# A change to a kernel

A Trainium2 kernel in raw Bass. Each change is traced through the code before it is run; then its result is given, and at the end why.

## The inputs

From the reference program:

~~~python
kernel_name = 'mk_prb_d1_jaxref_r8_7fb352'
~~~

The reference program's inputs, by name, type and shape:

~~~text
L0_attn_x: float32 [4, 1024, 128]
L0_attn_ln1_w: float32 [128]
L0_attn_ln1_b: float32 [128]
L0_attn_wqkv_w: float32 [128, 384]
L0_attn_wg_w: float32 [128, 128]
L0_attn_wo_w: float32 [128, 128]
L0_attn_gn_w: float32 [2]
L0_attn_gn_b: float32 [2]
L0_attn_ln2_w: float32 [128]
L0_attn_ln2_b: float32 [128]
L0_attn_w1_w: float32 [128, 128]
L0_attn_w1_b: float32 [128]
L0_attn_w2_w: float32 [128, 128]
L0_attn_w2_b: float32 [128]
L0_ffn_Wfc_s: float32 [128, 512]
L0_ffn_bfc_s: float32 [512]
L0_ffn_Wproj_s: float32 [512, 128]
L0_ffn_bproj_s: float32 [128]
L0_ffn_Wr: float32 [128, 8]
L0_ffn_Wfc: float32 [8, 128, 512]
L0_ffn_bfc: float32 [8, 512]
L0_ffn_Wproj: float32 [8, 512, 128]
L0_ffn_bproj: float32 [8, 128]
~~~

## The kernel

This version passes the check below. Parts that the changes do not touch are left out, as marked.

~~~python
from contextlib import ExitStack
import numpy as np
import concourse.bass as bass
from concourse import mybir
ALU = mybir.AluOpType
# ... lines 6 to 11 stand in the diff
TILES = B * S // P
GROUPS = TILES // 4
TB = S // P
NH, HD, ROT = 2, 64, 32
E, HID = 8, 512
HC = HID // P
EPS = 1e-5
# ... lines 19 to 24 stand in the diff
    inv_freq = (f4(1.0) / np.power(f4(10000.0), half / f4(ROT))).astype(f4)
    t = np.arange(S, dtype=f4)
    freqs = np.repeat((t[:, None] * inv_freq).astype(f4), 2, axis=-1).astype(np.float64)
    base = ((half + 0.4 * ROT) / (1.4 * ROT)).astype(np.float64)
    scale = base[None, :] ** ((t.astype(np.float64) - S // 2) / 512.0)[:, None]
    scale = np.concatenate((scale, scale), axis=-1)
    sign = np.where(np.arange(ROT) % 2 == 0, -1.0, 1.0)
    cos, sin = np.cos(freqs), np.sin(freqs) * sign
    both = lambda a: np.stack([a * scale, a / scale], 1)
# ... lines 34 to 54 left out
def pipeline(eng, outer, inner, stages):
    longest = max(lag for lag, _ in stages)
    filled = (longest + 1) // inner + 1
    def step(o, i):
        for lag, fn in stages:
            oo, ii = o + (i - lag) // inner, (i - lag) % inner
            if not isinstance(oo, int) or 0 <= oo < outer:
                fn(oo, ii)
    for o in range(filled):
        for i in range(inner):
            step(o, i)
    if outer - filled == 1:
        filled, o = outer, outer - 1
        for i in range(inner):
            step(o, i)
    if filled < outer:
        with eng.Fori(filled, outer) as o:
            for i in range(inner):
                step(o, i)
    for i in range(longest):
        step(outer, i)
def groups(eng, stages):
    pipeline(eng, 1, GROUPS, [(lag, lambda o, i, fn=fn: fn(i)) for lag, fn in stages])
def by_group(fn):
    return lambda b, u: fn(2 * b + u // 4) if u % 4 == 3 else None
def by_sequence(fn):
    return lambda b, u: fn(b) if u == TB - 1 else None
def wait(eng, sem, n):
    if not isinstance(n, int) or n > 0:
        eng.wait_ge(sem, n)
def build(nc, a, const, cols, out):
    with ExitStack() as ctx:
        def sb(name, shape, dt=F32):
            return ctx.enter_context(nc.sbuf_tensor(name, shape, dt))
        def sem(name):
            return ctx.enter_context(nc.semaphore(name))
        bank = [ctx.enter_context(nc.psum_tensor(f"bank{i}", [P, 512], F32)) for i in range(2)]
        pair = ctx.enter_context(nc.psum_tensor("bank2_3", [P, 2, 512], F32))
        bank += [pair[:, 0, :], pair[:, 1, :]]
        bank += [ctx.enter_context(nc.psum_tensor(f"bank{i}", [P, 512], F32)) for i in range(4, 8)]
        slots_x = nc.dram_tensor("slots_x", (RT * P, D), F32, kind="Internal").ap()
        slots_y = nc.dram_tensor("slots_y", (RT * P, D), F32, kind="Internal").ap()
        cst = sb("cst", [P, const.shape[1]])
        C = {k: cst[:, lo:hi] for k, (lo, hi) in cols.items()}
        ident, ones = C["ident"], C["ones"]
        ropec = C["ropec"].rearrange("p (t s d) -> p t s d", t=TB, s=2)
        ropes = C["ropes"].rearrange("p (t s d) -> p t s d", t=TB, s=2)
        decq = C["decq"].rearrange("p (t n) -> p t n", t=TB)
        deck = C["deck"].rearrange("p (t h) -> p t h", t=TB)
        w_in = sb("w_in", [P, 384])
        wg = sb("wg", [P, D])
        wo, w1, w2 = sb("wo", [P, D]), sb("w1", [P, D]), sb("w2", [P, D])
# ... lines 107 to 113 stand in the diff
        out_bias = sb("out_bias", [P, D])
        gn_rows = sb("gn_rows", [NH, 2])
        gn = sb("gn", [P, 2])
        R_FC, R_FCS, R_L1W, R_L1B, R_L2W, R_L2B, R_W1B = 0, 32, 36, 37, 38, 39, 40
        N_ROWS = 41
        x_all = sb("x_all", [P, TILES, D])
        xn_all = sb("xn_all", [P, TILES, D])
        xnT = sb("xnT", [P, TILES * P])
        hT = sb("hT", [P, TILES * P])
        gate_all = sb("gate_all", [P, TILES * P])
        y2_all = gate_all[:, :].rearrange("p (t d) -> p t d", d=D)
        ret_all = sb("ret_all", [P, TILES * P])
        stats = sb("stats", [P, 4, 4, 6])
        mv = sb("mv", [P, 4, 4, 2])
        ve = sb("ve", [P, 4, 4])
        ra, rb, rc = sb("ra", [P, 4, 4]), sb("rb", [P, 4, 4]), sb("rc", [P, 4])
# ... lines 130 to 141 stand in the diff
        qk = work[:, 1536:3584].rearrange("p (r n) -> p r n", r=8)
        rt1_r, rt2_r = sb("rt1", [P, 2, 2, NH, ROT]), sb("rt2", [P, 2, 2, NH, ROT])
        kT = work[:, 3584:4096].rearrange("p (r n) -> p r n", r=4)
        vd = hr[:, :, :, :].rearrange("p r u n -> p (r u) n")
        qT = tr[:, :, :].rearrange("p r (u n) -> p (r u) n", n=P)
        stm = ys[:, :, :, :].rearrange("p r (u h) n -> p (r u) h n", h=NH)
        rs = sb("rs", [P, 4, D])
        yg = sb("yg", [P, 4, 2, D])
        ob = wfc[:, 3072:4096].rearrange("p (r u n) -> p r u n", r=2, u=4)
        lg = sb("lg", [P, TILES, E])
        oh1, oh2 = sb("oh1", [P, TILES, E]), sb("oh2", [P, TILES, E])
        spare = ret_all[:, :]
# ... lines 154 to 172 stand in the diff
            fc_ready gs_done proj_ready acc_done xs_in0 xs_in1 xt_ready xt_copied h_ready hs_copied ht2_ready hb_done gelu_done y_ready
            ys_done st_done0 st_done1 roped vd_done qkt_ready st_ready state_ready o_ready gath0 gath1 gath2 gath3 combined gsum_ready
# ... lines 175 to 181 stand in the diff
        out_d = out.rearrange("b (t p) d -> p (b t) d", p=P)
        one_row = lambda v: v.rearrange("(o n) -> o n", o=1)
        @block.sync
        def _(sp):
            def sp_wait(sem, n):
                wait(sp, sem, n)
                if not isinstance(n, int):
                    sp.sem_inc(s["sp_passed"], 1)
            def load_x(k):
                sp.dma_start(x_all[:, 4 * k:4 * k + 4, :], x_d[:, 4 * k:4 * k + 4, :]).then_inc(s[f"x_in{k}"], 16)
            load_x(0)
            late = cols["ropec"][0]
            sp.dma_start(cst[:, 0:late], const[:, 0:late]).then_inc(s["cst_in"], 16)
            for k in range(1, GROUPS):
                load_x(k)
            for i, v in enumerate((a["L0_attn_ln1_w"], a["L0_attn_ln1_b"], a["L0_attn_ln2_w"], a["L0_attn_ln2_b"], a["L0_attn_w1_b"])):
                sp.dma_start(rows[R_L1W + i:R_L1W + i + 1, :], one_row(v)).then_inc(s["vec_in"], 16)
            sp.dma_start(rows[R_FC:R_FC + E * HC, :], a["L0_ffn_bfc"].rearrange("e (c p) -> (e c) p", p=P)).then_inc(s["vec_in"], 16)
            sp.dma_start(rows[R_FCS:R_FCS + HC, :], a["L0_ffn_bfc_s"].rearrange("(c p) -> c p", p=P)).then_inc(s["vec_in"], 16)
            sp.dma_start(out_rows[0:1, :], one_row(a["L0_attn_w2_b"])).then_inc(s["vec_in"], 16)
            sp.dma_start(out_rows[1:2, :], one_row(a["L0_ffn_bproj_s"])).then_inc(s["vec_in"], 16)
            sp.dma_start(gn_rows[:, 0:1], a["L0_attn_gn_w"].rearrange("(n o) -> n o", o=1)).then_inc(s["vec_in"], 16)
            sp.dma_start(gn_rows[:, 1:2], a["L0_attn_gn_b"].rearrange("(n o) -> n o", o=1)).then_inc(s["vec_in"], 16)
            sp.dma_start(wr[:, :], a["L0_ffn_Wr"]).then_inc(s["wr_in"], 16)
            for k in range(GROUPS):
                sp.wait_ge(s["xn_done"], k + 1)
                sp.dma_start(xn_all[:, 4 * k:4 * k + 4, :], xr[:, k % 2, :, :]).then_inc(s[f"xn_kept{k}"], 16)
            sp.wait_ge(s["zero_in"], 1)
            sp.dma_start(slots_x.rearrange("(p q n) d -> p q (n d)", p=P, n=2), zeros[:, :].unsqueeze(1).broadcast_to([P, RT // 2, 256])).then_inc(s["zeroed"], 16)
# ... lines 211 to 227 stand in the diff
            def store_slots(o, i):
                done, n, q = 8 * o + 4 * i + 4, 16 * o, 2 * o + i
                sp_wait(s["ys_done"], done)
                sp_wait(s[f"st_done{i}"], n)
                sp.dma_start(slots_y.rearrange("(q u p) d -> q p u d", u=4, p=P)[bass.ds(q, 1)].rearrange("q p u d -> p (q u) d"), ys[:, i, :, :]).then_inc(s[f"st_done{i}"], 16)
            sp.wait_ge(s["scattered"], 16 * 2 * TILES)
            sp.wait_ge(s["proj_ready"], GROUPS)
            pipeline(sp, BLOCKS // 2, 2, [(0, load_slots), (2, store_slots)])
            def store_out(o, i):
# ... lines 237 to 239 left out
                sp.dma_start(out_d[:, bass.ds(t, 4), :], ob[:, i, :, :]).then_inc(s[f"out_done{i}"], 16)
            pipeline(sp, B, 2, [(0, store_out)])
            sp.wait_ge(s["out_done0"], 16 * B)
            sp.wait_ge(s["out_done1"], 16 * B)
        @block.tensor
        def _(pe):
# ... lines 246 to 249 left out
            pe.matmul(bank[6][:, D:D + 2], C["heads"][0:NH, :], gn_rows[:, :], start=True, stop=True).then_inc(s["pre_pe"], 1)
            pe.wait_ge(s["wr_in"], 16)
            def p1_transpose(k):
                i = k % 2
                pe.wait_ge(s["xn_done"], k + 1)
                wait(pe, s["ht_done"], k - 1)
                for u in range(4):
                    pe.transpose(bank[i][:, u * P:(u + 1) * P], xr[:, i, u, :], ident)
                for u in range(4):
                    last = pe.transpose(bank[2 + i][:, u * P:(u + 1) * P], hr[:, i, u, :], ident)
                last.then_inc(s["tr_ready"], 1)
            def p1_logits(k):
                pe.wait_ge(s["xnt_done"], k + 1)
                for u in range(4):
                    at = 4 * k + u
                    last = pe.matmul(bank[4][:, at * E:(at + 1) * E], xnT[:, at * P:(at + 1) * P], wr[:, :], start=True, stop=True)
                last.then_inc(s["lg_ready"], 1)
            groups(pe, [(0, p1_transpose), (1, p1_logits)])
            def ranks():
# ... lines 269 to 328 stand in the diff
            def take(n):
                wait(pe, s[f"drained{n}"], used[n])
                used[n] += 1
            def project(b, u):
                k = TB * b + u
                take(0)
                pe.matmul(bank[0][:, 0:384], hT[:, k * P:(k + 1) * P], w_in[:, :], start=True, stop=True).then_inc(s["qkv_ready"], 1)
            def qk_transpose(b, u):
                k = TB * b + u
                pe.wait_ge(s["roped"], k + 1)
                take(1)
                for j in range(2):
                    last = pe.transpose(bank[1][:, j * P:(j + 1) * P], qk[:, u % 8, j * P:(j + 1) * P], ident)
                last.then_inc(s["qkt_ready"], 1)
            def scores(b, u):
# ... lines 344 to 346 left out
                for h in range(NH):
                    hp = slice(h * HD, (h + 1) * HD)
                    last = pe.matmul(pair[:, h, 0:P], kT[hp, u % 4, :], qT[hp, u % 8, :], start=True, stop=True)
                last.then_inc(s["st_ready"], 1)
                pe.wait_ge(s["vd_done"], k + 1)
                take(4)
                pe.matmul(bank[4][:, 0:D], qk[:, u % 8, P:2 * P], vd[:, u % 8, :], start=(u == 0), stop=True, skip_group_check=True).then_inc(s["state_ready"], 1)
            def outputs(b, u):
                k = TB * b + u
                pe.wait_ge(s["drained2"], k + 1)
                wait(pe, s["drained4"], k)
# ... lines 358 to 360 left out
                for h in range(NH):
                    hp = slice(h * HD, (h + 1) * HD)
                    last = pe.matmul(bank[5][hp, 0:P], vd[:, u % 8, hp], stm[:, u % 4, h, :], start=(u == 0), stop=True, skip_group_check=True)
                last.then_inc(s["o_ready"], 1)
# ... lines 365 to 368 left out
            def wo_mm(k):
                pe.wait_ge(s["yt_done"], k + 1)
                take(6)
                for v in range(4):
                    last = pe.matmul(bank[6][:, v * P:(v + 1) * P], yT[:, k % 2, v * P:(v + 1) * P], wo[:, :], start=True, stop=True)
                last.then_inc(s["wo_ready"], 1)
            def z_transpose(k):
                pe.wait_ge(s["z0_done"], k + 1)
                take(6)
                for v in range(4):
                    last = pe.transpose(bank[6][:, v * P:(v + 1) * P], xr[:, k % 2, v, :], ident)
                last.then_inc(s["t2_ready"], 1)
            def w1_mm(k):
# ... lines 382 to 402 stand in the diff
            act.activation(vec[:, 0:N_ROWS], bank[5][:, 0:N_ROWS], ACT.Copy)
            act.activation(out_bias[:, :], bank[6][:, 0:D], ACT.Copy)
            act.activation(gn[:, :], bank[6][:, D:D + 2], ACT.Copy).then_inc(s["pre_act"], 1)
            act.wait_ge(s["pre_act"], 1)
            def p1_copy(k):
                act.wait_ge(s["tr_ready"], k + 1)
                act.activation(xnT[:, k * 512:(k + 1) * 512], bank[k % 2][:, :], ACT.Copy).then_inc(s["xnt_done"], 1)
                act.activation(hT[:, k * 512:(k + 1) * 512], bank[2 + k % 2][:, :], ACT.Identity, bias=vec[:, R_L1B:R_L1B + 1], scale=vec[:, R_L1W:R_L1W + 1]).then_inc(s["ht_done"], 1)
# ... lines 411 to 442 stand in the diff
                k = TB * b + u
                act.wait_ge(s["qkv_ready"], k + 1)
                wait(act, s["roped"], k - 3)
                wait(act, s["vd_done"], k - 3)
                act.activation(raw[:, u % 4, :], bank[0][:, 0:384], ACT.Copy).then_inc(s["drained0"], 1)
            def kt_copy(b, u):
                k = TB * b + u
                act.wait_ge(s["qkt_ready"], k + 1)
                wait(act, s["o_ready"], k - 7)
                wait(act, s["st_ready"], k - 3)
                act.activation(qT[:, u % 8, :], bank[1][:, 0:P], ACT.Copy)
                act.activation(kT[:, u % 4, :], bank[1][:, P:2 * P], ACT.Copy).then_inc(s["drained1"], 1)
            def r_copy(b, u):
                k = TB * b + u
                act.wait_ge(s["state_ready"], k + 1)
                wait(act, s["o_ready"], k - 2)
                for h in range(NH):
                    hp = slice(h * HD, (h + 1) * HD)
                    last = act.activation(rs[hp, u % 4, hp], bank[4][hp, hp], ACT.Copy)
                last.then_inc(s["drained4"], 1)
            def norm_first(b):
                act.wait_ge(s["drained5"], TB * (b + 1))
                wait(act, s["gsq_ready"], b)
                act.activation(squares[:, 0, :], ret_all[:, b * S:(b + 1) * S], ACT.Copy, accum_out=gsum[:, b:b + 1]).then_inc(s["gsum_ready"], 1)
            def norm_second(b):
                act.wait_ge(s["gmean_ready"], b + 1)
                act.activation(squares[:, 1, :], ret_all[:, b * S:(b + 1) * S], ACT.Square, bias=gnm[:, b:b + 1], accum_out=gsq[:, b:b + 1]).then_inc(s["gsq_ready"], 1)
            def yn(k):
                act.wait_ge(s["gac_ready"], k // 2 + 1)
                wait(act, s["yt_done"], k - 1)
                act.activation(yn_r[:, k % 2, :], ret_all[:, k * 512:(k + 1) * 512], ACT.Identity,
                               bias=gnc[:, k // 2:k // 2 + 1], scale=gna[:, k // 2:k // 2 + 1]).then_inc(s["yn_done"], 1)
            def z_copy(k):
                act.wait_ge(s["t2_ready"], k + 1)
                wait(act, s["m1_ready"], k - 1)
                act.activation(zT[:, k % 2, :], bank[6][:, :], ACT.Identity, bias=vec[:, R_L2B:R_L2B + 1], scale=vec[:, R_L2W:R_L2W + 1]).then_inc(s["drained6"], 1)
            def ffn_gelu(k):
# ... lines 480 to 491 stand in the diff
            pool.memset(rs[:, :, :], 0.0).then_inc(s["rs_zero"], 1)
            pool.wait_ge(s["cst_in"], 16)
            chain = [0]
            def link(ins):
                chain[0] += 1
                ins.then_inc(s["link_p"], 1)
                pool.wait_ge(s["link_p"], chain[0])
            def rsqrt(k):
                i = k % 4
                pool.wait_ge(s["ve_ready"], k + 1)
                wait(pool, s["xn_done"], k - 3)
# ... lines 503 to 507 left out
                pool.tensor_tensor(rb[:, i, :], rb[:, i, :], ra[:, i, :], ALU.mult).then_inc(s["r_ready"], 1)
            groups(pool, [(0, rsqrt)])
            pool.wait_ge(s["idx_ready"], 1)
# ... lines 511 to 529 left out
            for t in range(TILES):
# ... lines 531 to 533 left out
                for j, idx in enumerate((idx1, idx2)):
                    pool.indirect_dma_start(out=yg[:, t % 4, j, :], out_offset=None, in_=slots_y,
                                            in_offset=bass.IndirectOffsetOnAxis(ap=idx[:, t:t + 1], axis=0)).then_inc(s[f"gath{t % 4}"], 16)
# ... lines 537 to 539 left out
                pool.tensor_tensor(vd[:, t % 8, :].rearrange("p (h d) -> p h d", h=NH), raw[:, t % 4, 256:384].rearrange("p (h d) -> p h d", h=NH),
                                   deck[:, u, :].unsqueeze(2).broadcast_to([P, NH, HD]), ALU.mult).then_inc(s["vd_done"], 1)
# ... lines 542 to 545 left out
        def _(dve):
            chain = [0]
            def link(ins):
                chain[0] += 1
                ins.then_inc(s["link_v"], 1)
                dve.wait_ge(s["link_v"], chain[0])
            def moments(x4, i, k, stat, aggr, ready):
                for u in range(4):
                    last = dve.bn_stats(stats[:, i, u, :], x4(u))
                last.then_inc(s[stat], 1)
                dve.wait_ge(s[stat], k + 1)
                for u in range(4):
                    last = dve.bn_aggr(mv[:, i, u, :], stats[:, i, u, :])
                last.then_inc(s[aggr], 1)
                dve.wait_ge(s[aggr], k + 1)
                dve.tensor_scalar(ve[:, i, :], mv[:, i, :, 1], EPS, None, ALU.add).then_inc(s[ready], 1)
# ... lines 562 to 564 left out
            def p1_norm(k):
# ... lines 566 to 568 left out
                wait(dve, s["tr_ready"], k - 1)
                for r, ring in ((ra, xr), (rb, hr)):
                    for u in range(4):
                        last = dve.tensor_scalar(ring[:, k % 2, u, :], x_all[:, 4 * k + u, :], mv[:, k % 4, u, 0:1], r[:, k % 4, u:u + 1], ALU.subtract, ALU.mult)
                last.then_inc(s["xn_done"], 1)
            groups(dve, [(0, p1_moments), (2, p1_norm)])
            em8 = C["em8"].unsqueeze(1).broadcast_to([P, TILES, E])
            wide = lambda m: m[:, :].unsqueeze(2).broadcast_to([P, TILES, E])
# ... lines 577 to 588 left out
            dve.tensor_tensor(ta[:, :, :], oh1[:, :, :], oh2[:, :, :], ALU.add).then_inc(s["mask_ready"], 1)
            dve.tensor_tensor(dd[:, :], m2[:, :], m1[:, :], ALU.subtract).then_inc(s["dd_ready"], 1)
# ... lines 591 to 593 left out
            link(dve.tensor_tensor_scan(flat(cum), C["ones"], flat(tot), 0.0, ALU.mult, ALU.add))
# ... lines 595 to 601 left out
            link(dve.tensor_tensor_scan(endp[:, :], C["ones"][:, 0:E], pad[:, :], 0.0, ALU.mult, ALU.add))
            link(dve.tensor_tensor(pad[:, :], endp[:, :], pad[:, :], ALU.subtract))
            link(dve.tensor_tensor(adj[:, :], pad[:, :], adj[:, :], ALU.subtract))
            link(dve.tensor_tensor(posn[:, :, :], cum[:, :, :], tot[:, :, :], ALU.subtract))
            link(dve.tensor_tensor(posn[:, :, :], posn[:, :, :], adj[:, :].unsqueeze(2).broadcast_to([P, E, TILES]), ALU.add))
            link(dve.tensor_tensor(posn[:, :, :], posn[:, :, :], by_e(bank[5][:, 0:256].rearrange("p (t e) -> p t e", e=E)), ALU.add))
            for oh, idx in ((oh1, idx1), (oh2, idx2)):
                link(dve.tensor_tensor(tb[:, :, :], oh[:, :, :], posn[:, :, :].rearrange("p e t -> p t e"), ALU.mult))
                link(dve.tensor_reduce(im[:, :], tb[:, :, :], AX.X, ALU.add))
                last = dve.tensor_copy(idx[:, :], im[:, :])
# ... lines 612 to 657 stand in the diff
                k = o - 1
                n, g, r = xnT[:, bass.ds(512 * k, 512)], gate_all[:, bass.ds(512 * k, 512)], tr[:, 0, :]
                part = tr[:, 0, (i - 2) % 4 * P:((i - 2) % 4 + 1) * P]
                f = (
                    lambda: dve.scalar_tensor_tensor(n, n, 2.0, n, ALU.add, ALU.mult),
                    lambda: dve.tensor_scalar(r, n, 2.0, None, ALU.add),
                    *[lambda: dve.reciprocal(part, part)] * 4,
                    lambda: dve.tensor_tensor(n, n, r, ALU.mult),
                    lambda: dve.tensor_tensor(g, g, n, ALU.mult),
                )[i]
                dve.wait_ge(s["mish_steps"], 8 * k + i + 1)
# ... lines 669 to 675 stand in the diff
                wait(dve, s["state_ready"], k - 7)
                src = raw[:, u % 4, 0:256].rearrange("p (s h d) -> p s h d", s=2, h=NH)
                dst = qk[:, u % 8, :].rearrange("p (s h d) -> p s h d", s=2, h=NH)
                rt1, rt2 = rt1_r[:, u % 2], rt2_r[:, u % 2]
                wait(dve, s["roped"], k - 1)
                over = lambda m, n: m.unsqueeze(2).broadcast_to([P, 2, NH, n])
                dve.tensor_tensor(rt1[:, :, :, :], src[:, :, :, 0:ROT], over(ropec[:, u, :, :], ROT), ALU.mult)
                dve.tensor_tensor(rt2[:, :, :, 0::2], src[:, :, :, 1:ROT:2], over(ropes[:, u, :, 0::2], ROT // 2), ALU.mult)
                dve.tensor_tensor(rt2[:, :, :, 1::2], src[:, :, :, 0:ROT:2], over(ropes[:, u, :, 1::2], ROT // 2), ALU.mult).then_inc(s["rot_parts"], 1)
                dve.tensor_copy(dst[:, :, :, ROT:HD], src[:, :, :, ROT:HD])
                dve.wait_ge(s["rot_parts"], k + 1)
                dve.tensor_tensor(dst[:, :, :, 0:ROT], rt1[:, :, :, :], rt2[:, :, :, :], ALU.add).then_inc(s["roped"], 1)
            def mask(b, u):
                k = TB * b + u
                dve.wait_ge(s["st_ready"], k + 1)
                wait(dve, s["o_ready"], k - 3)
                dve.tensor_tensor(stm[:, u % 4, :, :], pair[:, :, 0:P],
                                  C["causal"].unsqueeze(1).broadcast_to([P, NH, P]), ALU.mult).then_inc(s["drained2"], 1)
            def ret_out(b, u):
                k = TB * b + u
                dve.wait_ge(s["o_ready"], k + 1)
                dve.tensor_tensor(ret_all[:, k * P:(k + 1) * P], bank[5][:, 0:P], decq[:, u, :], ALU.mult).then_inc(s["drained5"], 1)
            def combine(b, u):
# ... lines 699 to 701 left out
                for j, g in enumerate((g1, g2)):
                    dve.scalar_tensor_tensor(x1, yg[:, u % 4, j, :], g[:, bass.ds(k, 1)], x1, ALU.mult, ALU.add).then_inc(s["part_sums" if j == 0 else "combined"], 1)
                    if j == 0:
                        dve.wait_ge(s["part_sums"], k + 1)
            def norm_mean(b):
                dve.wait_ge(s["gtot_ready"], b + 1)
                dve.tensor_scalar(gnm[:, b:b + 1], bank[7][:, 0:1], -1.0 / (S * HD), None, ALU.mult).then_inc(s["gmean_ready"], 1)
                dve.wait_ge(s["gmean_ready"], b + 1)
                dve.sem_inc(s["drained7"], 1)
            def norm_var(b):
                dve.wait_ge(s["gtot2_ready"], b + 1)
                dve.tensor_scalar(gva[:, b:b + 1], bank[7][:, 0:1], 1.0 / (S * HD), EPS, ALU.mult, ALU.add).then_inc(s["gve_ready"], 1)
                dve.wait_ge(s["gve_ready"], b + 1)
                dve.sem_inc(s["drained7"], 1)
            def norm_scale(b):
                dve.wait_ge(s["gr_ready"], b + 1)
                dve.tensor_tensor(gna[:, b:b + 1], gvb[:, b:b + 1], gn[:, 0:1], ALU.mult).then_inc(s["gna_ready"], 1)
                dve.wait_ge(s["gna_ready"], b + 1)
                dve.scalar_tensor_tensor(gnc[:, b:b + 1], gnm[:, b:b + 1], gna[:, b:b + 1], gn[:, 1:2], ALU.mult, ALU.add).then_inc(s["gac_ready"], 1)
            def y_mul(k):
                dve.wait_ge(s["yn_done"], k + 1)
                wait(dve, s["wo_ready"], k - 1)
                dve.tensor_tensor(yT[:, k % 2, :], yn_r[:, k % 2, :], gate_all[:, k * 512:(k + 1) * 512], ALU.mult).then_inc(s["yt_done"], 1)
            def y2(k):
                y4 = y2_all[:, 4 * k:4 * k + 4, :]
                dve.wait_ge(s["wo_ready"], k + 1)
                dve.tensor_tensor(y4, bank[6][:, :].rearrange("p (t d) -> p t d", t=4), xn_all[:, 4 * k:4 * k + 4, :], ALU.add).then_inc(s["drained6"], 1)
                dve.wait_ge(s["drained6"], 2 * k + 1)
                moments(lambda v: y2_all[:, 4 * k + v, :], k % 2, k, "st2", "ag2", "ve2_ready")
            def z0(k):
                dve.wait_ge(s["r2_ready"], k + 1)
                for v in range(4):
                    last = dve.tensor_scalar(xr[:, k % 2, v, :], y2_all[:, 4 * k + v, :], mv[:, k % 2, v, 0:1], ra[:, k % 2, v:v + 1], ALU.subtract, ALU.mult)
                last.then_inc(s["z0_done"], 1)
                x4 = x_all[:, 4 * k:4 * k + 4, :]
                dve.tensor_tensor(x4, x4, y2_all[:, 4 * k:4 * k + 4, :], ALU.add).then_inc(s["xy_done"], 1)
# ... lines 738 to 743 left out
                dve.sem_inc(s["drained7"], 1)
# ... lines 745 to 769 left out
~~~

## The check

Each version is built for the chip and then run in the instruction-level simulator with its race detector on. The run must end, and the outputs must be finite and agree with the reference within bounds. A version can fail by a data race, a semaphore race, a deadlock, NaN or inf, wrong values, a read of memory that it has not written, or a refusal by the build. The simulator fills memory that was never written with NaN and refuses most reads of bytes that still belong to an earlier tile.

## Change 1, to the kernel above

~~~diff
--- before.py
+++ after.py
@@ -6,6 +6,7 @@
 ACT = mybir.ActivationFunctionType
 AX = mybir.AxisListType
 F32 = mybir.dt.float32
+F16 = mybir.dt.float16
 I32 = mybir.dt.int32
 P = 128
 B, S, D = 4, 1024, 128
@@ -19,6 +20,8 @@
 BLOCKS = TILES * 2 // 4 + 2
 RT = 4 * BLOCKS
 NBH = B * NH
+XS = 4096.0
+TOP = 14
 def constants():
     f4 = np.float32
     half = np.arange(0, ROT, 2, dtype=f4)
@@ -107,7 +110,12 @@
         wr = sb("wr", [P, E])
         wfc_s, wproj_s = sb("wfc_s", [P, HID]), sb("wproj_s", [P, HC, D])
         wfc, wproj = sb("wfc", [P, E * HID]), sb("wproj", [P, E * HC * D])
-        bproj = sb("bproj", [E, D])
+        bproj = sb("bproj", [P, E * D])
+        wfc16 = wfc[:, :].bitcast(F16).rearrange("p (s n) -> p s n", s=2)
+        amax, scale, inverse = sb("amax", [P, 1]), sb("scale", [P, 1]), sb("inverse", [P, 1])
+        amax_row, exponent = sb("amax_row", [1, 1]), sb("exponent", [P, 1], I32)
+        bias16 = sb("bias16", [P, E * HC])
+        gelu_scale = sb("gelu_scale", [P, 1])
         rows = sb("rows", [48, P])
         vec = sb("vec", [P, 48])
         out_rows = sb("out_rows", [2, D])
@@ -130,12 +138,12 @@
         xr, hr = sb("xr", [P, 2, 4, D]), sb("hr", [P, 2, 4, D])
         tr = sb("tr", [P, 2, 512])
         work = sb("work", [P, 4096])
+        wfc32 = ret_all[:, :]
         gs = work[:, :].rearrange("p (r c n) -> p r c n", r=2, c=HC)
         xin = work[:, 0:1024].rearrange("p (r u n) -> p r u n", r=2, u=4)
-        hs = work[:, 1024:2048].rearrange("p (r n) -> p r n", r=2)
-        hb = work[:, 2048:3072].rearrange("p (r n) -> p r n", r=2)
-        gt = work[:, 3072:4096].rearrange("p (r n) -> p r n", r=2)
-        xts = sb("xts", [P, 2, P])
+        hb = work[:, 1024:3072].rearrange("p (r n) -> p r n", r=4)
+        x16 = xr[:, :, :, :].rearrange("p r u n -> p (r u n)").bitcast(F16).rearrange("p (s r n) -> p s r n", s=2, r=2)
+        xh, xl = x16[:, 0], x16[:, 1]
         ys = sb("ys", [P, 2, 4, D])
         zeros = sb("zeros", [P, 256])
         raw = work[:, 0:1536].rearrange("p (r n) -> p r n", r=4)
@@ -154,19 +162,17 @@
         ta, tb = (spare[:, j * 256:(j + 1) * 256].rearrange("p (t e) -> p t e", e=E) for j in range(2))
         m1, m2, im = sb("m1", [P, TILES]), sb("m2", [P, TILES]), sb("im", [P, TILES])
         dd, g1, g2 = sb("dd", [P, TILES]), sb("g1", [P, TILES]), sb("g2", [P, TILES])
-        gate = sb("gate", [P, TILES, E])
         tot, cum, posn = (spare[:, j * 256:(j + 1) * 256].rearrange("p (e t) -> p e t", e=E) for j in range(2, 5))
         cnt, pad, endp, adj = (sb(n, [P, E]) for n in ("cnt", "pad", "endp", "adj"))
         cnti = sb("cnti", [P, E], I32)
         idx1, idx2 = sb("idx1", [P, TILES], I32), sb("idx2", [P, TILES], I32)
         ended = ret_all[0:1, 1280:1280 + RT * E].rearrange("p (j e) -> p j e", e=E)
         tile_e = sb("tile_e", [1, RT])
-        off_w, off_b = sb("off_w", [1, RT], I32), sb("off_b", [1, RT], I32)
+        off_w, off_b, off_y = (sb(n, [1, RT], I32) for n in ("off_w", "off_b", "off_y"))
         gsum, gsq, gnm, gva, gvb, gna, gnc = (sb(n, [P, B]) for n in ("gsum", "gsq", "gnm", "gva", "gvb", "gna", "gnc"))
         squares = wproj[:, 0:2048].rearrange("p (r n) -> p r n", r=2)
         yn_r = wproj[:, 2048:3072].rearrange("p (r n) -> p r n", r=2)
         yT, zT, aT = (wfc[:, j * 1024:(j + 1) * 1024].rearrange("p (r n) -> p r n", r=2) for j in range(3))
-        gT = sb("gT", [E, 2, 512])
         names = """x_in2 xn_kept2 x_in3 xn_kept3 x_in4 xn_kept4 x_in5 xn_kept5 x_in6 xn_kept6 x_in7 xn_kept7
             tables_in cst_in vec_in win_in wr_in wshared_in wexp_in watt_in zero_in x_in0 x_in1 xn_kept0 xn_kept1 zeroed pre_pe pre_act ve_ready r_ready
             xn_done tr_ready xnt_done ht_done lg_ready link_v link_p mask_ready rank_ready dd_ready ex_ready idx_ready off_ready scattered
@@ -175,7 +181,8 @@
             gtot_ready gmean_ready gsq_ready gtot2_ready gve_ready gr_ready gac_ready mish_exp rsq sp_passed stats_landed st1 ag1 st2 ag2
             bias_done rot_parts part_sums xy_done yn_done tg_ready wo_ready ve2_ready r2_ready z0_done t2_ready m1_ready m2_ready fin_ready
             out_done0 out_done1 clamped const drained0 drained1 drained2 drained4 drained5 drained6 drained7 g_kept g_ready gna_ready
-            mish_steps qkv_ready rs_zero yt_done""".split()
+            mish_steps temps_free amax_ready amaxt_ready arow_ready abc_ready scale_ready high_done low_done split_done xh_done xl_done
+            qkv_ready rs_zero yt_done""".split()
         s = {n: sem(n) for n in names}
         block = ctx.enter_context(nc.Block())
         x_d = a["L0_attn_x"].rearrange("b (t p) d -> p (b t) d", p=P)
@@ -211,17 +218,18 @@
             sp.dma_start(wfc_s[:, :], a["L0_ffn_Wfc_s"]).then_inc(s["wshared_in"], 16)
             sp.dma_start(wproj_s[:, :, :], a["L0_ffn_Wproj_s"].rearrange("(c p) d -> p c d", p=P)).then_inc(s["wshared_in"], 16)
             sp.dma_start(wg[:, :], a["L0_attn_wg_w"]).then_inc(s["wshared_in"], 16)
-            sp.dma_start(wfc[:, :].rearrange("p (e n) -> p e n", e=E), a["L0_ffn_Wfc"].rearrange("e p n -> p e n")).then_inc(s["wexp_in"], 16)
-            sp.dma_start(wproj[:, :].rearrange("p (e c d) -> p e c d", e=E, c=HC), a["L0_ffn_Wproj"].rearrange("e (c p) d -> p e c d", p=P)).then_inc(s["wexp_in"], 16)
+            sp.dma_start(wproj[:, :].rearrange("p (e c d) -> p e c d", e=E, c=HC), a["L0_ffn_Wproj"].rearrange("e (c p) d -> p e c d", p=P)).then_inc(s["watt_in"], 16)
+            sp.wait_ge(s["temps_free"], 1)
+            sp.dma_start(wfc32.rearrange("p (e n) -> p e n", e=E), a["L0_ffn_Wfc"].rearrange("e p n -> p e n")).then_inc(s["wexp_in"], 16)
+            sp.dma_start(bproj[:, :], one_row(a["L0_ffn_bproj"].rearrange("e d -> (e d)")).broadcast_to([P, E * D])).then_inc(s["watt_in"], 16)
             for h in range(NH):
                 sp.dma_start(w_in[:, :].rearrange("p (s h d) -> p s h d", s=3, h=NH)[:, :, h, :],
                              a["L0_attn_wqkv_w"].rearrange("p (h s d) -> p s h d", h=NH, s=3)[:, :, h, :]).then_inc(s["win_in"], 16)
             sp.dma_start(cst[:, late:], const[:, late:]).then_inc(s["tables_in"], 16)
             for w, v in ((wo, "wo"), (w1, "w1"), (w2, "w2")):
                 sp.dma_start(w[:, :], a[f"L0_attn_{v}_w"]).then_inc(s["watt_in"], 16)
-            sp.dma_start(bproj[:, :], a["L0_ffn_bproj"]).then_inc(s["watt_in"], 16)
             def load_slots(o, i):
-                read, n, q = 8 * o + 4 * i - 4, 16 * o, 2 * o + i
+                read, n, q = 2 * o + i - 1, 16 * o, 2 * o + i
                 sp_wait(s["xt_ready"], read)
                 sp_wait(s[f"xs_in{i}"], n)
                 sp.dma_start(xin[:, i, :, :], slots_x.rearrange("(q u p) d -> q p u d", u=4, p=P)[bass.ds(q, 1)].rearrange("q p u d -> p (q u) d")).then_inc(s[f"xs_in{i}"], 16)
@@ -269,60 +277,66 @@
                 pe.wait_ge(s["mask_ready"], 1)
                 pe.matmul(bank[5][:, 0:256], C["before"], ta[:, :, :].rearrange("p t e -> p (t e)"), start=True, stop=True)
                 pe.matmul(bank[6][:, 0:256], ones[:, 0:P], ta[:, :, :].rearrange("p t e -> p (t e)"), start=True, stop=True).then_inc(s["rank_ready"], 1)
-            def fc(o, i):
-                k = 2 * o + i
+            def fc(k):
                 for c in range(HC):
                     wait(pe, s["gs_done"], HC * (k - 1) + c + 1)
-                    pe.matmul(bank[c][:, :], wfc_s[:, c * P:(c + 1) * P], xnT[:, bass.ds(k * 512, 512)], start=True, stop=True).then_inc(s["fc_ready"], 1)
+                    pe.matmul(bank[c][:, :], wfc_s[:, c * P:(c + 1) * P], xnT[:, k * 512:(k + 1) * 512], start=True, stop=True).then_inc(s["fc_ready"], 1)
                 wait(pe, s["clamped"], k)
-                pe.matmul(bank[4][:, :], wg[:, :], hT[:, bass.ds(k * 512, 512)], start=True, stop=True).then_inc(s["g_ready"], 1)
-            def proj(o, i):
-                k = 2 * o + i
+                pe.matmul(bank[4][:, :], wg[:, :], hT[:, k * 512:(k + 1) * 512], start=True, stop=True).then_inc(s["g_ready"], 1)
+            def proj(k):
                 pe.wait_ge(s["gs_done"], HC * (k + 1))
                 wait(pe, s["acc_done"], k)
                 for u in range(4):
                     for c in range(HC):
-                        last = pe.matmul(bank[7][:, u * P:(u + 1) * P], gs[:, i, c, u * P:(u + 1) * P], wproj_s[:, c, :], start=(c == 0), stop=(c == HC - 1))
+                        last = pe.matmul(bank[7][:, u * P:(u + 1) * P], gs[:, k % 2, c, u * P:(u + 1) * P], wproj_s[:, c, :], start=(c == 0), stop=(c == HC - 1))
                 last.then_inc(s["proj_ready"], 1)
+            def largest(k):
+                if k == 1:
+                    pe.wait_ge(s["amax_ready"], 1)
+                    pe.transpose(bank[5][0:1, 0:P], amax[:, :], ident).then_inc(s["amaxt_ready"], 1)
+                if k == 2:
+                    pe.wait_ge(s["arow_ready"], 1)
+                    pe.matmul(bank[6][:, 0:1], ones[0:1, 0:P], amax_row[:, :], start=True, stop=True).then_inc(s["abc_ready"], 1)
             pe.wait_ge(s["wshared_in"], 48)
             pe.wait_ge(s["ht_done"], GROUPS)
             ranks()
-            pipeline(pe, 4, 2, [(0, fc), (1, proj)])
+            groups(pe, [(0, fc), (1, proj), (1, largest)])
             pe.wait_ge(s["off_ready"], 1)
-            pe.wait_ge(s["wexp_in"], 32)
+            pe.wait_ge(s["split_done"], 1)
+            pe.wait_ge(s["watt_in"], 16 * 5)
             pe.wait_ge(s["acc_done"], GROUPS)
             def expert(o, i):
                 return pe.value_load(off_w[0:1, bass.ds(8 * o + i, 1)], min_val=0, max_val=(E - 1) * HID)
             def x_transpose(o, i):
-                k = 8 * o + i
                 if i % 4 == 0:
+                    q = 2 * o + i // 4
                     pe.wait_ge(s[f"xs_in{i // 4}"], 16 * (o + 1))
-                wait(pe, s["xt_copied"], k)
-                pe.transpose(bank[0][:, 0:P], xin[:, i // 4, i % 4, :], ident).then_inc(s["xt_ready"], 1)
+                    wait(pe, s["xl_done"], q - 1)
+                    for v in range(4):
+                        last = pe.transpose(bank[7 * (i // 4)][:, v * P:(v + 1) * P], xin[:, i // 4, v, :], ident)
+                    last.then_inc(s["xt_ready"], 1)
             def up(o, i):
                 k = 8 * o + i
                 e = expert(o, i)
-                pe.wait_ge(s["xt_copied"], k + 1)
-                wait(pe, s["hs_copied"], k - 1)
-                pe.matmul(bank[1 + i % 2][:, :], xts[:, i % 2, :], wfc[:, bass.ds(e, HID)], start=True, stop=True).then_inc(s["h_ready"], 1)
-            def h_transpose(o, i):
-                k = 8 * o + i
-                pe.wait_ge(s["hs_copied"], k + 1)
-                wait(pe, s["hb_done"], k - 1)
+                if i % 4 == 0:
+                    pe.wait_ge(s["xl_done"], 2 * o + i // 4 + 1)
+                wait(pe, s["hb_done"], k - 3)
+                v = slice(i % 4 * P, (i % 4 + 1) * P)
                 for c in range(HC):
-                    last = pe.transpose(bank[3 + i % 2][:, c * P:(c + 1) * P], hs[:, i % 2, c * P:(c + 1) * P], ident)
-                last.then_inc(s["ht2_ready"], 1)
+                    for j, (w, x) in enumerate(((0, xh), (0, xl), (1, xh))):
+                        last = pe.matmul(bank[1 + i % 4][:, c * P:(c + 1) * P], wfc16[:, w, bass.ds(e + c * P, P)], x[:, i // 4, v], start=(j == 0), stop=(j == 2))
+                last.then_inc(s["h_ready"], 1)
             def down(o, i):
                 k = 8 * o + i
                 e = expert(o, i)
                 pe.wait_ge(s["gelu_done"], k + 1)
                 wait(pe, s["ys_done"], k - 1)
                 for c in range(HC):
-                    last = pe.matmul(bank[5 + i % 2][:, 0:D], gt[:, i % 2, c * P:(c + 1) * P], wproj[:, bass.ds(e + c * D, D)], start=(c == 0), stop=(c == HC - 1))
+                    last = pe.matmul(bank[5 + i % 2][:, 0:D], hb[:, i % 4, c * P:(c + 1) * P], wproj[:, bass.ds(e + c * D, D)], start=(c == 0), stop=(c == HC - 1))
                 last.then_inc(s["y_ready"], 1)
-            pipeline(pe, RT // 8, 8, [(0, x_transpose), (1, up), (4, down), (2, h_transpose)])
+            pipeline(pe, RT // 8, 8, [(0, x_transpose), (4, up), (7, down)])
             pe.wait_ge(s["win_in"], 32)
-            pe.wait_ge(s["watt_in"], 64)
+            pe.wait_ge(s["watt_in"], 16 * 5)
             pe.wait_ge(s["ys_done"], RT)
             pe.wait_ge(s["rs_zero"], 1)
             used = dict.fromkeys(range(8), 0)
@@ -382,21 +396,15 @@
                 pe.wait_ge(s["drained6"], 2 * k + 2)
                 take(7)
                 pe.matmul(bank[7][:, :], w1[:, :], zT[:, k % 2, :], start=True, stop=True).then_inc(s["m1_ready"], 1)
-            def gate_transpose(k):
-                take(7)
-                for v in range(4):
-                    last = pe.transpose(bank[7][0:E, v * P:(v + 1) * P], gate[:, 4 * k + v, :], ident)
-                last.then_inc(s["tg_ready"], 1)
             def w2_mm(k):
                 take(7)
                 for v in range(4):
-                    pe.matmul(bank[7][:, v * P:(v + 1) * P], aT[:, k % 2, v * P:(v + 1) * P], w2[:, :], start=True, stop=False)
-                    last = pe.matmul(bank[7][:, v * P:(v + 1) * P], gT[:, k % 2, v * P:(v + 1) * P], bproj[:, :], start=False, stop=True)
+                    last = pe.matmul(bank[7][:, v * P:(v + 1) * P], aT[:, k % 2, v * P:(v + 1) * P], w2[:, :], start=True, stop=True)
                 last.then_inc(s["m2_ready"], 1)
             pipeline(pe, B, TB, [(0, project), (3, qk_transpose), (6, outputs), (4, scores),
                                  (8, by_sequence(lambda b: norm_sum(b, gsum, "gsum_ready", "gtot_ready"))),
                                  (10, by_sequence(lambda b: norm_sum(b, gsq, "gsq_ready", "gtot2_ready"))),
-                                 (16, by_group(gate_transpose)), (17, by_group(wo_mm)), (19, by_group(z_transpose)), (20, by_group(w1_mm)), (21, by_group(w2_mm))])
+                                 (17, by_group(wo_mm)), (19, by_group(z_transpose)), (20, by_group(w1_mm)), (21, by_group(w2_mm))])
         @block.scalar
         def _(act):
             act.wait_ge(s["pre_pe"], 1)
@@ -411,32 +419,31 @@
             groups(act, [(0, p1_copy)])
             act.wait_ge(s["dd_ready"], 1)
             act.activation(g2[:, :], dd[:, :], ACT.Exp).then_inc(s["ex_ready"], 1)
-            def shared_gelu(o, i):
-                k = 2 * o + i
+            def shared_gelu(k):
                 wait(act, s["proj_ready"], k - 1)
                 for c in range(HC):
                     act.wait_ge(s["fc_ready"], HC * k + c + 1)
-                    act.activation(gs[:, i, c, :], bank[c][:, :], ACT.Gelu_apprx_tanh, bias=vec[:, R_FCS + c:R_FCS + c + 1]).then_inc(s["gs_done"], 1)
-            pipeline(act, 4, 2, [(0, shared_gelu)])
+                    act.activation(gs[:, k % 2, c, :], bank[c][:, :], ACT.Gelu_apprx_tanh, bias=vec[:, R_FCS + c:R_FCS + c + 1]).then_inc(s["gs_done"], 1)
+            def high_part(k):
+                if k >= 4:
+                    part = slice((k - 4) * 1024, (k - 3) * 1024)
+                    act.wait_ge(s["scale_ready"], 1)
+                    act.activation(wfc16[:, 0, part], wfc32[:, part], ACT.Identity, scale=scale[:, 0:1]).then_inc(s["high_done"], 1)
+            groups(act, [(0, shared_gelu), (0, high_part)])
             act.wait_ge(s["clamped"], GROUPS)
             act.activation(xnT[:, :], xnT[:, :], ACT.Exp).then_inc(s["mish_exp"], 1)
             act.wait_ge(s["proj_ready"], GROUPS)
-            def xt_copy(o, i):
-                k = 8 * o + i
-                act.wait_ge(s["xt_ready"], k + 1)
-                wait(act, s["h_ready"], k - 1)
-                act.activation(xts[:, i % 2, :], bank[0][:, 0:P], ACT.Copy).then_inc(s["xt_copied"], 1)
-            def h_copy(o, i):
-                k = 8 * o + i
-                act.wait_ge(s["h_ready"], k + 1)
-                wait(act, s["ht2_ready"], k - 1)
-                act.activation(hs[:, i % 2, :], bank[1 + i % 2][:, :], ACT.Copy).then_inc(s["hs_copied"], 1)
+            def x_high(o, i):
+                if i % 4 == 0:
+                    q = 2 * o + i // 4
+                    act.wait_ge(s["xt_ready"], q + 1)
+                    wait(act, s["h_ready"], 4 * (q - 1))
+                    act.activation(xh[:, i // 4, :], bank[7 * (i // 4)][:, :], ACT.Copy, scale=XS).then_inc(s["xh_done"], 1)
             def gelu(o, i):
                 k = 8 * o + i
                 act.wait_ge(s["hb_done"], k + 1)
-                wait(act, s["y_ready"], k - 1)
-                act.activation(gt[:, i % 2, :], hb[:, i % 2, :], ACT.Gelu_apprx_tanh).then_inc(s["gelu_done"], 1)
-            pipeline(act, RT // 8, 8, [(0, xt_copy), (1, h_copy), (2, gelu)])
+                act.activation(hb[:, i % 4, :], hb[:, i % 4, :], ACT.Gelu_apprx_tanh, scale=gelu_scale[:, 0:1]).then_inc(s["gelu_done"], 1)
+            pipeline(act, RT // 8, 8, [(0, x_high), (4, gelu)])
             act.wait_ge(s["rs_zero"], 1)
             act.wait_ge(s["mish_steps"], 8 * GROUPS + 1)
             def qkv_copy(b, u):
@@ -480,12 +487,8 @@
                 act.wait_ge(s["m1_ready"], k + 1)
                 wait(act, s["m2_ready"], k - 1)
                 act.activation(aT[:, k % 2, :], bank[7][:, :], ACT.Gelu, bias=vec[:, R_W1B:R_W1B + 1]).then_inc(s["drained7"], 1)
-            def gate_copy(k):
-                wait(act, s["m2_ready"], k - 1)
-                act.wait_ge(s["tg_ready"], k + 1)
-                act.activation(gT[:, k % 2, :], bank[7][0:E, :], ACT.Copy).then_inc(s["drained7"], 1)
             pipeline(act, B, TB, [(0, qkv_copy), (3, kt_copy), (4, r_copy), (7, by_sequence(norm_first)), (9, by_sequence(norm_second)),
-                                  (15, by_group(yn)), (16, by_group(gate_copy)), (19, by_group(z_copy)), (20, by_group(ffn_gelu))])
+                                  (15, by_group(yn)), (19, by_group(z_copy)), (20, by_group(ffn_gelu))])
         @block.gpsimd
         def _(pool):
             pool.memset(zeros[:, :], 0.0).then_inc(s["zero_in"], 1)
@@ -612,46 +615,73 @@
                 if idx is idx1:
                     link(last)
             last.then_inc(s["idx_ready"], 1)
+            dve.wait_ge(s["idx_ready"], 1)
             link(dve.tensor_tensor(ended[:, :, :], C["slot"][0:1, :].unsqueeze(2).broadcast_to([1, RT, E]), endp[0:1, :].unsqueeze(1).broadcast_to([1, RT, E]), ALU.is_ge))
             link(dve.tensor_reduce(tile_e[:, :], ended[:, :, :], AX.X, ALU.add))
             link(dve.tensor_scalar(tile_e[:, :], tile_e[:, :], float(E - 1), None, ALU.min))
             link(dve.tensor_scalar(off_b[:, :], tile_e[:, :], float(HC), None, ALU.mult))
-            dve.tensor_scalar(off_w[:, :], tile_e[:, :], float(HID), None, ALU.mult).then_inc(s["off_ready"], 1)
+            link(dve.tensor_scalar(off_y[:, :], tile_e[:, :], float(D), None, ALU.mult))
+            dve.tensor_scalar(off_w[:, :], tile_e[:, :], float(HID), None, ALU.mult).then_inc(s["temps_free"], 1)
+            dve.wait_ge(s["temps_free"], 1)
+            dve.sem_inc(s["off_ready"], 1)
             dve.wait_ge(s["ex_ready"], 1)
             link(dve.tensor_scalar(g1[:, :], g2[:, :], 1.0, None, ALU.add))
             link(dve.reciprocal(g1[:, :], g1[:, :]))
             link(dve.tensor_tensor(g2[:, :], g2[:, :], g1[:, :], ALU.mult))
-            link(dve.tensor_tensor(gate[:, :, :], oh1[:, :, :], wide(g1), ALU.mult))
-            link(dve.tensor_tensor(tb[:, :, :], oh2[:, :, :], wide(g2), ALU.mult))
-            link(dve.tensor_tensor(gate[:, :, :], gate[:, :, :], tb[:, :, :], ALU.add))
-            def acc(o, i):
-                k = 2 * o + i
-                x4 = x_all[:, bass.ds(4 * k, 4), :]
+            def acc(k):
+                x4 = x_all[:, 4 * k:4 * k + 4, :]
                 dve.wait_ge(s["proj_ready"], k + 1)
                 dve.tensor_tensor(x4, x4, bank[7][:, :].rearrange("p (t d) -> p t d", t=4), ALU.add).then_inc(s["acc_done"], 1)
                 dve.wait_ge(s["acc_done"], k + 1)
                 dve.tensor_tensor(x4, x4, out_bias[:, :].unsqueeze(1).broadcast_to([P, 4, D]), ALU.add).then_inc(s["bias_done"], 1)
-            def gate_out(o, i):
-                k = 2 * o + i
+            def gate_out(k):
                 dve.wait_ge(s["g_ready"], k + 1)
-                dve.tensor_copy(gate_all[:, bass.ds(512 * k, 512)], bank[4][:, :]).then_inc(s["g_kept"], 1)
-                dve.tensor_scalar(xnT[:, bass.ds(512 * k, 512)], bank[4][:, :], 20.0, None, ALU.min).then_inc(s["clamped"], 1)
+                dve.tensor_copy(gate_all[:, k * 512:(k + 1) * 512], bank[4][:, :]).then_inc(s["g_kept"], 1)
+                dve.tensor_scalar(xnT[:, k * 512:(k + 1) * 512], bank[4][:, :], 20.0, None, ALU.min).then_inc(s["clamped"], 1)
+            def scale_steps(k):
+                if k == 0:
+                    dve.wait_ge(s["wexp_in"], 16)
+                    dve.tensor_reduce(amax[:, :], wfc32, AX.X, ALU.max, apply_absolute_value=True).then_inc(s["amax_ready"], 1)
+                if k == 1:
+                    dve.wait_ge(s["amaxt_ready"], 1)
+                    dve.tensor_reduce(amax_row[:, :], bank[5][0:1, 0:P], AX.X, ALU.max).then_inc(s["arow_ready"], 1)
+                if k == 2:
+                    dve.wait_ge(s["abc_ready"], 1)
+                    link(dve.tensor_scalar(amax[:, :], bank[6][:, 0:1], 2.0 ** -40, None, ALU.max))
+                    link(dve.tensor_scalar(exponent[:, :], amax[:, :].bitcast(I32), 23, None, ALU.logical_shift_right))
+                    link(dve.tensor_scalar(scale[:, :].bitcast(I32), exponent[:, :], -1, 2 * 127 + TOP, ALU.mult, ALU.add))
+                    link(dve.tensor_scalar(inverse[:, :].bitcast(I32), exponent[:, :], -TOP, None, ALU.add))
+                    link(dve.tensor_scalar(scale[:, :].bitcast(I32), scale[:, :].bitcast(I32), 23, None, ALU.logical_shift_left))
+                    link(dve.tensor_scalar(inverse[:, :].bitcast(I32), inverse[:, :].bitcast(I32), 23, None, ALU.logical_shift_left))
+                    link(dve.tensor_scalar(bias16[:, :], vec[:, R_FC:R_FC + E * HC], scale[:, 0:1], XS, ALU.mult, ALU.mult))
+                    dve.tensor_scalar(gelu_scale[:, :], inverse[:, 0:1], 1.0 / XS, None, ALU.mult).then_inc(s["scale_ready"], 1)
+                if k >= 4:
+                    part = slice((k - 4) * 1024, (k - 3) * 1024)
+                    dve.wait_ge(s["high_done"], k - 3)
+                    dve.scalar_tensor_tensor(wfc16[:, 1, part], wfc32[:, part], scale[:, 0:1], wfc16[:, 0, part], ALU.mult, ALU.subtract).then_inc(s["low_done"], 1)
             dve.wait_ge(s["pre_act"], 1)
-            pipeline(dve, 4, 2, [(0, gate_out), (1, acc)])
+            groups(dve, [(0, gate_out), (1, acc), (1, scale_steps)])
             dve.wait_ge(s["bias_done"], GROUPS)
+            dve.wait_ge(s["low_done"], 4)
+            dve.sem_inc(s["split_done"], 1)
+            def x_low(o, i):
+                if i % 4 == 0:
+                    dve.wait_ge(s["xh_done"], 2 * o + i // 4 + 1)
+                    dve.scalar_tensor_tensor(xl[:, i // 4, :], bank[7 * (i // 4)][:, :], XS, xh[:, i // 4, :], ALU.mult, ALU.subtract).then_inc(s["xl_done"], 1)
             def add_bias(o, i):
                 k = 8 * o + i
                 e = dve.value_load(off_b[0:1, bass.ds(k, 1)], min_val=0, max_val=(E - 1) * HC)
-                dve.wait_ge(s["ht2_ready"], k + 1)
-                wait(dve, s["gelu_done"], k - 1)
+                dve.wait_ge(s["h_ready"], k + 1)
+                wait(dve, s["y_ready"], k - 3)
                 c4 = lambda m: m.rearrange("p (c n) -> p c n", c=HC)
-                dve.tensor_tensor(c4(hb[:, i % 2, :]), c4(bank[3 + i % 2][:, :]), vec[:, bass.ds(e + R_FC, HC)].unsqueeze(2).broadcast_to([P, HC, P]), ALU.add).then_inc(s["hb_done"], 1)
+                dve.tensor_tensor(c4(hb[:, i % 4, :]), c4(bank[1 + i % 4][:, :]), bias16[:, bass.ds(e, HC)].unsqueeze(2).broadcast_to([P, HC, P]), ALU.add).then_inc(s["hb_done"], 1)
             def y_out(o, i):
                 k = 8 * o + i
                 dve.wait_ge(s["y_ready"], k + 1)
                 if i % 4 == 0:
                     wait(dve, s[f"st_done{i // 4}"], 16 * o)
-                dve.tensor_copy(ys[:, i // 4, i % 4, :], bank[5 + i % 2][:, 0:D]).then_inc(s["ys_done"], 1)
+                e = dve.value_load(off_y[0:1, bass.ds(k, 1)], min_val=0, max_val=(E - 1) * D)
+                dve.tensor_tensor(ys[:, i // 4, i % 4, :], bank[5 + i % 2][:, 0:D], bproj[:, bass.ds(e, D)], ALU.add).then_inc(s["ys_done"], 1)
             def mish(o, i):
                 if isinstance(o, int) and o == 0:
                     return
@@ -669,7 +699,8 @@
                 f().then_inc(s["mish_steps"], 1)
             dve.wait_ge(s["mish_exp"], 1)
             dve.sem_inc(s["mish_steps"], 1)
-            pipeline(dve, RT // 8, 8, [(0, add_bias), (2, y_out), (0, mish)])
+            dve.wait_ge(s["watt_in"], 16 * 5)
+            pipeline(dve, RT // 8, 8, [(1, x_low), (4, add_bias), (8, y_out), (0, mish)])
             def rope(b, u):
                 k = TB * b + u
                 dve.wait_ge(s["drained0"], k + 1)
~~~

### Trace

1. Hunks in order.
- Constants: `F16`, `XS`, `TOP`.
- Buffers: `bproj` becomes [P, 1024]; `wfc16` is an fp16 view of `wfc`. New: `amax`, `scale`, `inverse`, `amax_row`, `exponent`, `bias16`, `gelu_scale`.
- Views: `wfc32` = `ret_all`; `hb` = work[1024:3072] with four slots; `xh`, `xl` lie over `xr`. `xts`, `hs`, `gt`, `gate`, `gT` go; `off_y` comes.
- Semaphores: eleven names.
- SP: `wproj` and `bproj` count on `watt_in`; experts load into `wfc32` after `temps_free`; `load_slots` counts blocks.
- PE: static `fc`/`proj`, new `largest`, block transposes in banks 0/7, `up` in banks 1-4, `gate_transpose` removed.
- ACT: `high_part`, `x_high`, in-place `gelu`.
- DVE: `scale_steps`, `x_low`, `bias16`, bias in `y_out`, new lags.

2. Space. `bproj` adds 3584 bytes per partition; `gate` (1024), `gT` (4096) and `xts` (1024) leave. The small additions are under 500 bytes. The total shrinks.

3. Does the expert load overwrite temporaries in `ret_all`? `ta`..`posn` fill 0:1280, and `ended` fills 1280:1856 (RT = 72). SP waits `temps_free`, raised by the write of `off_w`, after `link` has waited on every use of `ended`. The copy into `idx2` is covered by `dve.wait_ge(s["idx_ready"], 1)`. PE's read of `ta` raises `rank_ready`; its wait is left out, but `posn` consumes that matmul. The later use of `tb` for `gate` is deleted. DVE can reach `temps_free` because the `wshared_in` loads precede SP's wait.

4. `watt_in` gets `wproj`, `bproj`, `wo`, `w1`, `w2`: 80. All three waits ask for 16 * 5, the full total, so no partial count can meet them. `wexp_in` has one DMA and one wait at 16.

5. Interlock of the group phase. `groups` runs lag 1 one trip later, with a tail for k = 7.
- DVE trip 1: `scale_steps(0)` raises `amax_ready`.
- PE trip 2: `fc(2)` needs `clamped` 2, from DVE trip 1; `largest(1)` transposes [128,1] into bank 5.
- DVE trip 2: `gate_out(2)`, `acc(1)`, then `amaxt_ready`, giving `arow_ready`.
- PE trip 3: `proj(2)` needs `acc_done` 2, already given; `largest(2)` broadcasts by K = 1.
- DVE trip 3: raises `scale_ready`.
- ACT trip 4: `high_part(4)`. DVE trip 5: `high_done` 1. The tail needs `high_done` 4, from ACT trip 7.
Every wait points to an earlier instruction in this order. Bank 5's former reader is the linked `posn` add, ahead of `amax_ready`.

6. Are the scale bits right? For biased exponent E of the maximum, `scale` has exponent field 268 - E, so value 2^(141-E). Scaled weights peak between 2^14 and 2^15, below fp16's limit. `inverse` has field E - 14, value 2^(E-141), the reciprocal. The floor 2^-40 gives E = 87, so field 73 is valid; a weight near 0.1 has E = 123 and fields 145 and 109. The arithmetic is on small integers, exact in fp32, and the shifts work on raw bits, as the Trainium skill's page on DVE scalar operands and raw-bit mode describes. Each step that feeds the next is linked.

7. Values through `up`. x times 4096: a normalised row of 128 cannot exceed about 11.3, so 46,300 fits fp16. The three products hi·hi, hi·lo, lo·hi drop only lo·lo. `bias16` carries scale times XS and `gelu_scale` is inverse / XS, so gelu sees the true sum. Output [hid chunk, slot] is already the transposed layout that `down` used. The maximum weight offset is 3584 + 384 + 128 = 4096, inside one half of `wfc16`. Each column group in a bank finishes its three matmuls before the next `start`, so cleared bits do no harm under the PSUM page's zero-region rule.

8. Rings. `up(k)` uses bank 1 + k%4 and waits `hb_done` k-3, which is `add_bias(k-4)`. `add_bias(k)` waits `y_ready` k-3, so `down(k-4)` has read that `hb` slot, after its in-place gelu. `x_high(q)` waits `h_ready` 4(q-1): all of block q-2. `x_transpose(q)` waits `xl_done` q-1, freeing its bank from block q-2. `load_slots(q)` waits `xt_ready` q-1, freeing that `xin` half. Banks 5/6 remain for `down`; bank 7's earlier reader is closed by `acc_done`, and bank 4's by `clamped`, which ACT waits for before `x_high`.

9. Deadlock by step number t in the slot loops. PE t needs DVE t-1 (`ys_done` t-8), DVE t-3 (`xl_done`), DVE t-4 (`hb_done`) and ACT t-3 (`gelu_done`). DVE t needs PE t (`h_ready`) and ACT t-1. ACT t needs PE t and DVE t (`hb_done` t-3). First trips: PE 4 issues `up(0)` after DVE 1's `x_low(0)`; PE 7 issues `down(0)`; DVE 8 issues `y_out(0)`; PE 9's `down(2)` needs `ys_done` 1. Middle: `store_slots(q-2)` needs DVE step 4q+3, which needs no block past q, already loaded. Last: PE's tail of seven and DVE's of eight finish k = 71. No cycle appears.

10. Does lag 8 disturb `mish`? `filled` becomes 9//8+1 = 2, so o = 1 is static: `mish` has k = 0, and `bass.ds(0, 512)` is a plain slice. The loop gives o = 2..8 and the tail drops o = 9. Steps total 64 + 1, the count ACT awaits.

11. `xh`/`xl` over `xr`: the earlier readers are PE, closed through `tr_ready`, and the `xn_kept` DMAs. SP loads slots only after `scattered`; the scatter's wait on `xn_kept` stands in left-out lines. The slot contents derive from those copies.

12. `y_out` adds `bproj` at e·128, at most 896 + 128. `combine` then weights it, giving the same gated bias that the removed `gT` matmul gave. `down` accumulates fp32 as before.

13. Removed gate path: `take(7)` and its `drained7` increment leave together; `w2_mm` becomes a single matmul with start and stop. `tg_ready` has no waiter left.

14. Operands: `scalar_tensor_tensor` in `x_low` has one PSUM tensor; mixed fp32/fp16 converts at the stream. Fp16 matmuls take both operands as fp16. A register-held offset now sits on the stationary side, for which the Trainium skill does not say otherwise than the alignment rule; multiples of 128 elements keep it. `apply_absolute_value` cannot be settled from printed lines.

15. Weighing: no ordering, value or count fault has appeared. The riskiest new access is the expert DMA into `ret_all`, closed by `sp.wait_ge(s["temps_free"], 1)`; next is reuse of `xr`, resting partly on unseen lines. Remaining doubt is a builder refusal on the dynamic fp16 weights or the bitcasts. The forecast is that the version passes.

Verdict before the run: it passes the check (chance of passing: 77 in 100).

### Result

The version passed the check.

## Why change 1 passed

A near version deadlocked:

~~~text
DeadlockException: Deadlock detected!
simulate(): machine quiescent with 52 timeline(s) still parked — deadlock:
  core 0 I-106: parked on SemWait { wait: SyncWait { sync_type: semaphore, id: 146, ant_name: Some("proj_ready"), wait_mode: sem_ge_imm, wait_value: Some(8), wait_reg: None }, receive_overhead_ns: 0 }
  core 0 I-407: parked on SemWait { wait: SyncWait { sync_type: semaphore, id: 147, ant_name: Some("acc_done"), wait_mode: sem_ge_imm, wait_value: Some(1), wait_reg: None }, receive_overhead_ns: 29 }
[cut]
~~~

From that version to this one:

~~~diff
--- before.py
+++ after.py
@@ -661,5 +661,5 @@
                     dve.scalar_tensor_tensor(wfc16[:, 1, part], wfc32[:, part], scale[:, 0:1], wfc16[:, 0, part], ALU.mult, ALU.subtract).then_inc(s["low_done"], 1)
             dve.wait_ge(s["pre_act"], 1)
-            groups(dve, [(0, gate_out), (0, scale_steps), (1, acc)])
+            groups(dve, [(0, gate_out), (1, acc), (1, scale_steps)])
             dve.wait_ge(s["bias_done"], GROUPS)
             dve.wait_ge(s["low_done"], 4)
~~~

The change ties DVE's group loop to PE's at a new point. `scale_steps(1)` waits on `amaxt_ready`, which only PE's `largest(1)` raises. `largest` has lag 1 and stands after `proj`, so in trip 2 PE issues `fc(2)`, `proj(1)`, `largest(1)`. Before its matmuls `proj(1)` runs `wait(pe, s["acc_done"], k)` with k = 1, so it needs `acc(0)`.

In this version the line is `groups(dve, [(0, gate_out), (1, acc), (1, scale_steps)])`. DVE issues `acc(0)` in trip 1 and reaches `scale_steps(1)` only in trip 2, after `acc(1)`. PE can then pass `proj(1)` and do the transpose.

The near version had `scale_steps` at lag 0, ahead of `acc`. In trip 1 DVE stops in `scale_steps(1)` on `amaxt_ready`, with `acc(0)` still behind it. PE stops in `proj(1)`. That matches the message: I-407 is parked on `acc_done` at 1. I-106, parked on `proj_ready` at 8, is likely SP's `sp.wait_ge(s["proj_ready"], GROUPS)`, a follower. The message as printed is cut and does not show DVE's wait on `amaxt_ready`; that half comes from the code.

The rule is from the code: each engine block issues its waits in program order, so no wait may stand ahead of the increment its producer needs.

The trace in hindsight. The forecast was right. Step 5 decided it: it walked the group trips and placed `acc` before the wait on `amaxt_ready`. It tested `proj(2)` against `acc_done` 2 but did not write out the tighter pair, `proj(1)` against `acc_done` 1, where the near version stopped; the order it gives covers that too. The pass settles the doubts of steps 14 and 15 for the build and simulator: `apply_absolute_value`, the bitcasts and the register-held offset on the fp16 weights. It shows nothing about the chip. Step 11, and in step 3 the wait on `rank_ready`, rested in part on left-out lines.

To carry over. When a change adds a round trip between two engines inside loops pipelined with lags, write out each engine's stage order for the first trips, and check that no new wait stands ahead of an increment the other engine needs before it can answer.
